# A change to a kernel

A Trainium2 kernel in raw Bass. Each change is traced through the code before it is run; then its result is given, and at the end why.

## The inputs

From the reference program:

~~~python
kernel_name = 'mk_cond_resid_d2_seqx_r8_08b205'
~~~

The reference program's inputs, by name, type and shape:

~~~text
x: float32 [128, 32, 256]
cond_2048: float32 [128, 256]
L0_cond_W_emb: float32 [256, 512]
L0_cond_b_emb: float32 [512]
L0_cond_g_norm: float32 [256]
L0_cond_W_qkv: float32 [256, 768]
L0_cond_g_q: float32 [16]
L0_cond_g_k: float32 [16]
L0_cond_W_out: float32 [256, 256]
L1_cond_W_ih: float32 [256, 768]
L1_cond_W_hh: float32 [256, 768]
L1_cond_b_ih: float32 [768]
L1_cond_b_hh: float32 [768]
~~~

## The kernel

This version passes the check below. Parts that the changes do not touch are left out, as marked.

~~~python
from contextlib import ExitStack
import concourse.bass as bass
from concourse import mybir
F32 = mybir.dt.float32
F32R = mybir.dt.float32r
ALU = mybir.AluOpType
ACT = mybir.ActivationFunctionType
AX_X = mybir.AxisListType.X
P = 128
B, T, D = 128, 32, 256
HEADS, DH = 16, 16
KC = D // P
GB = P // T
NG = B // GB
HC = HEADS // KC
PB = 32
NB = P // PB
KEY_STRIPS = ((0, 1), (1, 2), (3, 1))
BANK = 512
VW = DH + 1
RMS_EPS = 1e-6
SUM_SCALE_X = (4.0 / D) ** 0.5
SUM_SCALE_QK = (4.0 / DH) ** 0.5
LAG_QK = 3
PE_X2T, PE_V, PE_S, PE_PV, PE_QKT, PE_OUT, PE_XT, PE_QK = 11, 4, 7, 8, 5, 10, 2, 3
ACT_LN, ACT_V, ACT_X2T, ACT_QKT, ACT_EXP, ACT_SQX, ACT_SQK, ACT_OT, ACT_XN, ACT_XHAT = 1, 4, 11, 5, 7, 0, 3, 9, 2, 1
DVE_QKN, DVE_SS, DVE_OT, DVE_MAX, DVE_RCP, DVE_XMOD, DVE_RES, DVE_O, DVE_PT = 4, 3, 8, 6, 7, 1, 9, 7, 6
POOL_XN, POOL_KEYS, POOL_OT, POOL_XLO, POOL_NEWTON = 3, 6, 10, 3, 1
SP_V, SP_KEYS = 5, 6
UNROLL = 4
FIRST_INPUTS = 13
FIRST_NORMED = 4
# ... lines 33 to 38 stand in the diff
    nc: bass.Bass, x, cond, w_emb, b_emb, g_norm, w_qkv, g_q, g_k, w_out, w_ih, w_hh, b_ih, b_hh, out,
):
    ctx = ExitStack()
    with ctx:
        def sb(name, shape, dt=F32):
            return ctx.enter_context(nc.sbuf_tensor(name, shape, dt))
        def bank(name):
            return ctx.enter_context(nc.psum_tensor(name, [P, BANK], F32))
        def sem(name):
            return ctx.enter_context(nc.semaphore(name))
        ident = sb("ident", [P, P])
        stage_w = sb("stage_w", [P, KC, 3 * D])
        stage_wo = sb("stage_wo", [P, KC, D])
        w_emb_sb = sb("w_emb_sb", [P, KC, 2 * D])
        w_hh_sb = sb("w_hh_sb", [P, KC, 3 * D])
        wqkv_hi = sb("wqkv_hi", [P, KC, 3 * D], F32R)
        wqkv_lo = sb("wqkv_lo", [P, KC, 3 * D], F32R)
        wo_parts = sb("wo_parts", [P, 2, KC, D], F32R)
        wo_hi, wo_lo = wo_parts[:, 0, :, :], wo_parts[:, 1, :, :]
        pair_hi = wo_parts
        wih_hi = sb("wih_hi", [P, KC, 3 * D], F32R)
        wih_lo = sb("wih_lo", [P, KC, 3 * D], F32R)
        vec_rows = sb("vec_rows", [8, P])
        vec_cols = sb("vec_cols", [P, 8])
        bemb = vec_cols[:, 0:4]
        gnorm = vec_cols[:, 4:6]
        gq_col, gk_col = vec_cols[:, 6:7], vec_cols[:, 7:8]
        bemb1 = sb("bemb1", [P, KC])
        gqk = sb("gqk", [P, 1])
        head_rows = sb("head_rows", [P, P // DH])
        parity = sb("parity", [P, 2])
        gqk_parity = sb("gqk_parity", [P, 2])
        mod_scale = sb("mod_scale", [P, KC, NG, GB])
        mod_shift = sb("mod_shift", [P, KC, NG, GB])
        condT = sb("condT", [P, KC, B])
        h = sb("h", [P, 4, D])
        hT_hi = sb("hT_hi", [P, KC, B], F32R)
        hT_lo = sb("hT_lo", [P, KC, B], F32R)
        x2_rows = w_emb_sb[:, :, :].rearrange("p c (s d) -> p (c s) d", s=2)
        cond_sb = h[:, 3, :]
        x_in = sb("x_in", [P, NG, D + 1])
# ... lines 80 to 198 left out
        v_ready = sem("v_ready")
# ... lines 200 to 221 left out
        x2T_ps = sem("x2T_ps")
        x2T_ready = sem("x2T_ready")
# ... lines 224 to 246 left out
        def group(base, u, lag, count=NG):
            g = base + (u - lag)
            if isinstance(g, int) and not 0 <= g < count:
                return None
            return g
        def later(g, n):
            return not isinstance(g, int) or g >= n
# ... lines 254 to 265 left out
        def turn_is(base, u, number):
            return isinstance(base, int) and base + u == number
        def capped(g, n):
            return min(g + n, NG) if isinstance(g, int) else g + n
        def norm_item(base, u, lag):
            n = group(base, u, lag, NG + LAG_QK)
            return None if isinstance(n, int) and n < LAG_QK else n
        def norm_columns(n):
            return 0, (NS - 1 if isinstance(n, int) and not FIRST_NORMED <= n < NG else NS)
# ... lines 275 to 278 left out
        def pair_index(base, n):
            return (base // 4) * 2 + n if isinstance(base, int) else turn[0] * 2 + n
        def has_pair(base, n):
            return not isinstance(base, int) or base // 2 + n < T // 2
# ... lines 283 to 298 left out
        def _(sp):
# ... lines 300 to 322 left out
            def place_values(v, slot):
                sp.wait_ge(v_ready, v + 1)
                for b in range(2 if isinstance(v, int) and v in SHARED_VALUES else GB):
# ... lines 326 to 329 left out
            def place_keys(g, slot):
                sp.wait_ge(k_masked_ready, g + 1)
                strips = KEY_STRIPS[:-1] if isinstance(g, int) and g == NG - 1 else KEY_STRIPS
# ... lines 333 to 337 left out
            def body(base, u):
                if turn_is(base, u, SP_V):
                    place_values(0, 0)
                    place_values(1, 1)
                g = group(base, u, SP_KEYS)
                if g is not None:
                    place_keys(g, (u - SP_KEYS) % 2)
                if turn_is(base, u, SP_KEYS):
                    place_values(2, 2)
                v = group(base, u, SP_V)
                if v is not None and not (isinstance(v, int) and (v <= 2 or v >= NG - 3)):
                    place_values(v, (u - SP_V) % 4)
                v = group(base, u, SP_V + 1)
                if isinstance(v, int) and v >= NG - 3:
                    place_values(v, (u - SP_V - 1) % 4)
                if turn_is(base, u, SP_KEYS + 1):
# ... lines 354 to 382 left out
        def _(pool):
# ... lines 384 to 388 left out
            def mask_keys(k, slot):
# ... lines 390 to 392 left out
                if isinstance(k, int) and k == 0:
# ... lines 394 to 398 left out
            def shift(g, slot):
                pool.wait_ge(xmod_ready, g + 1)
                if isinstance(g, int) and g == 0:
# ... lines 402 to 425 left out
                    pool.wait_ge(w_ps, o - 1)
                pool.tensor_tensor(oT_lo[:, slot, :].rearrange("p (c b t) -> p b c t", c=KC, b=GB),
                                   oT[:, slot, :].rearrange("p (b c t) -> p b c t", c=KC, b=GB),
                                   oT_hi[:, slot, :].bitcast(F32).rearrange("p (c b t) -> p b c t", c=KC, b=GB),
                                   ALU.subtract).then_inc(oT_lo_ready, 1)
            def input_low_part(g, slot):
                pool.wait_ge(xn_hi_ready, g + 1)
                if later(g, 2):
                    pool.wait_ge(v_ps, g - 1)
                pool.tensor_tensor(xn_lo[:, slot, :], xn[:, slot, :], xn_hi[:, slot, :].bitcast(F32),
                                   ALU.subtract).then_inc(xn_lo_ready, 1)
            def newton(n, nslot):
                lo, hi = norm_columns(n)
                y0, a, b = rs0[:, nslot, lo:hi], newton_a[:, nslot, lo:hi], newton_b[:, nslot, lo:hi]
                pool.wait_ge(rs0_ready, n + 1)
                pool.tensor_tensor(a, y0, y0, ALU.mult).then_inc(newton_step, 1)
                pool.wait_ge(newton_step, (n - LAG_QK) * 3 + 1)
                pool.tensor_tensor(b, a, ss[:, nslot, lo:hi], ALU.mult).then_inc(newton_step, 1)
                pool.wait_ge(newton_step, (n - LAG_QK) * 3 + 2)
                pool.tensor_tensor(a, threes[:, lo:hi], b, ALU.subtract).then_inc(newton_step, 1)
                pool.wait_ge(newton_step, (n - LAG_QK) * 3 + 3)
                pool.tensor_tensor(rs[:, nslot, lo:hi], a, y0, ALU.mult).then_inc(rs_ready, 1)
            def body(base, u):
                g = group(base, u, POOL_XN)
                if g is not None:
                    shift(g, (u - POOL_XN) % 2)
                k = group(base, u, POOL_KEYS)
                if k is not None:
                    mask_keys(k, (u - POOL_KEYS) % 2)
                if turn_is(base, u, POOL_XLO + 1):
                    first_state()
                o = group(base, u, POOL_OT)
                if o is not None and not turn_is(base, u, NG - 1 + POOL_OT):
                    attention_low_part(o, (u - POOL_OT) % 2)
                g = group(base, u, POOL_XLO)
                if g is not None:
                    input_low_part(g, (u - POOL_XLO) % 2)
                n = norm_item(base, u, POOL_NEWTON)
                if n is not None:
                    newton(n, (u - POOL_NEWTON) % 2)
# ... lines 466 to 472 stand in the diff
            def state_weights(k, half):
                cols = slice(half * 3 * P, half * 3 * P + 3 * P)
                pool.wait_ge(whh_hi_ready, k + 1)
                pool.tensor_tensor(wqkv_lo[:, k, cols], w_hh_sb[:, k, cols], wqkv_hi[:, k, cols].bitcast(F32),
                                   ALU.subtract).then_inc(whh_lo_ready, 1)
            pool.memset(threes[:, :], 3.0).then_inc(threes_ready, 1)
            pool.memset(square_qk[:, :, DH:DH + 1], 4.0 * RMS_EPS).then_inc(eps_ready, 1)
            pool.memset(v_rows[:, :, :, DH:VW], 1.0).then_inc(ones_ready, 1)
            pool.memset(v_diag[:, :, :, :, :], 0.0).then_inc(ones_ready, 1)
            pool.wait_ge(threes_ready, 1)
            pool.wait_ge(ones_ready, 2)
            pool.wait_ge(qk_loaded[1], 16)
            pool.tensor_copy(wqkv_hi[:, 1, 0:2 * D], stage_w[:, 1, 0:2 * D]).then_inc(wqk_hi_ready[1], 1)
            pool.wait_ge(wqk_hi_ready[1], 1)
            pool.wait_ge(first_norm, 6)
            pool.tensor_tensor(wqkv_lo[:, 1, 0:2 * D], stage_w[:, 1, 0:2 * D], wqkv_hi[:, 1, 0:2 * D].bitcast(F32),
                               ALU.subtract).then_inc(wqk_ready, 1)
            pipeline(pool, body, NG - 1 + POOL_OT)
            pool.wait_ge(x2T_ready, NG)
            def high_pair(u, slot):
                pool.tensor_copy(pair_hi[:, slot, :, :], x2T_pair(u)).then_inc(pair_hi_ready, 1)
            def low_pair(u, slot):
                pool.wait_ge(pair_hi_ready, u + 1)
                pool.sem_inc(pair_high_seen, 1)
                pool.tensor_tensor(pair_lo[:, slot, :, :], x2T_pair(u), pair_hi[:, slot, :, :].bitcast(F32),
                                   ALU.subtract).then_inc(pair_lo_ready, 1)
            pool.wait_ge(pair_lo_ready, 1)
            high_pair(1, 1)
            low_pair(1, 1)
            def step(base, s):
                t = base + s
                for c in range(KC):
                    pool.wait_ge(z_ready[c], t + 1)
                    pool.tensor_tensor(zh[:, c, :], z_g[:, c, :], h[:, (s + 3) % 4, c * P:c * P + P],
                                       ALU.mult).then_inc(zh_ready[c], 1)
                if isinstance(t, int) and t == T - 1:
                    return
                pool.wait_ge(h_ready[0], t + 1)
                pool.wait_ge(h_ready[1], t + 1)
                pool.wait_ge(x2_loaded[s], 4 * base + 16)
# ... lines 513 to 521 left out
        def _(act):
# ... lines 523 to 558 left out
            def second_norms():
                second = slice(FIRST_PAIR, FIRST_NORMED)
                act.wait_ge(ssx_ready, FIRST_NORMED)
                act.activation(norm_first[:, 2, second], norm_first[:, 0, second], ACT.Ln).then_inc(ln_ready, LAG_QK)
                act.wait_ge(ln_ready, LAG_QK)
                act.activation(norm_first[:, 3, second], norm_first[:, 2, second], ACT.Exp, scale=-0.5)\
                   .then_inc(rs0_ready, LAG_QK)
# ... lines 566 to 574 left out
            def place_values(v, first, last):
                act.wait_ge(v_ready, v + 1)
# ... lines 577 to 608 left out
            def roots(n, nslot):
                lo, hi = norm_columns(n)
                act.wait_ge(ssqk_ready, n - LAG_QK + 1)
# ... lines 612 to 617 left out
            def values(v, slot):
# ... lines 619 to 621 left out
                act.copy(v_rows[:, slot, :, 0:DH], p_v.rearrange("p (h d) -> p h d", h=HEADS)).then_inc(v_ready, 1)
            def result(d):
                act.wait_ge(x2T_ps, d + 1)
                act.copy(x2T[:, :].rearrange("p (c t g b) -> p c t g b", c=KC, t=T, b=GB)[:, :, :, d, :],
                         p_x2T.rearrange("p (c b t) -> p c t b", c=KC, b=GB)).then_inc(x2T_ready, 1)
            def first_pair_columns():
                act.wait_ge(x2T_ready, NG - 1)
# ... lines 629 to 636 left out
            def store_results(o, slot):
                act.wait_ge(x2_ready, o + 1)
                groups = out_groups[:, bass.ds(o - 1, 2), :] if not isinstance(o, int) else out_groups[:, o - 1:o + 1, :]
                act.dma_start(groups, x2[:, slot - 1:slot + 1, :]).then_inc(x2_stored[slot // 2], 16)
            def queries_keys(g, slot):
                act.wait_ge(qkT_ps, g + 1)
                if later(g, 2):
                    act.wait_ge(k_masked_ready, g - 1)
                    act.wait_ge(s_ps, g - 1)
                act.copy(qkT[:, slot, :], p_qkT[:, :]).then_inc(qkT_ready, 1)
# ... lines 647 to 649 left out
            def input_squares(n, nslot):
                if isinstance(n, int):
# ... lines 652 to 654 left out
                        for loaded in x_loaded[FIRST_LOOPED // 4:]:
                            act.wait_ge(loaded, 16)
                act.wait_ge(ssx_ready, n)
                if later(n, LAG_QK + 2):
                    act.wait_ge(rs_ready, n - LAG_QK - 1)
                act.sem_inc(square_x_free, 1)
                act.activation(square_x[:, :], x_in[:, n, :], ACT.Square, scale=SUM_SCALE_X,
                               accum_out=ss[:, nslot, NS - 1:NS]).then_inc(ssx_ready, 1)
            def query_key_squares(g, slot):
                act.wait_ge(qk_ps, g + 1)
                if isinstance(g, int) and g == 0:
                    act.wait_ge(eps_ready, 2)
                act.activation(square_qk[:, :, 0:DH], p_qk[slot][:, :].rearrange("p (h d) -> p h d", d=DH), ACT.Square,
                               scale=SUM_SCALE_QK).then_inc(sq_ready, 1)
            def attention_high_part(g, slot):
                act.wait_ge(oT_ready, g + 1)
                if later(g, 2):
                    act.wait_ge(w_ps, g - 1)
                act.copy(oT_hi[:, slot, :].rearrange("p (c b t) -> p b c t", c=KC, b=GB),
                         oT[:, slot, :].rearrange("p (b c t) -> p b c t", c=KC, b=GB)).then_inc(oT_hi_ready, 1)
            def input_high_part(m, slot):
                act.wait_ge(xn_ready, m + 1)
                if later(m, 2):
                    act.wait_ge(v_ps, m - 1)
                act.copy(xn_hi[:, slot, :], xn[:, slot, :]).then_inc(xn_hi_ready, 1)
            def scaled_input(n, slot):
                first = isinstance(n, int) and n < FIRST_NORMED
                if first and n < FIRST_PAIR:
                    act.wait_ge(first_norm, 6)
                elif first:
                    act.wait_ge(second_norm, 4)
                else:
                    act.wait_ge(rs_ready, n - LAG_QK + 1)
                if later(n, 2):
                    act.wait_ge(xT_ps, n - 1)
                act.sem_inc(xhat_free, 1)
                act.activation(xhat[:, slot, :], x_in[:, n, 0:D], ACT.Copy,
                               scale=norm_first[:, 6, n:n + 1] if first else rs[:, slot, NS - 1:NS])\
                   .then_inc(xhat_ready, 1)
            def body(base, u):
# ... lines 695 to 700 stand in the diff
                if turn_is(base, u, NG - 1 + ACT_X2T):
                    act.wait_ge(gates_clear[1], 1)
                    set_gates(1)
# ... lines 704 to 715 stand in the diff
                    exponentials(g, (u - ACT_EXP) % 2)
                for c in range(KC):
                    if turn_is(base, u, NG + c):
                        gate_weights(c)
                n = group(base, u, ACT_SQX)
                if n is not None and later(n, FIRST_NORMED):
                    input_squares(n, (u - ACT_SQX) % 2)
                g = group(base, u, ACT_SQK)
                if g is not None:
                    query_key_squares(g, (u - ACT_SQK) % 2)
# ... lines 726 to 731 stand in the diff
                if m is not None:
                    input_high_part(m, (u - ACT_XN) % 2)
                n = group(base, u, ACT_XHAT)
                if n is not None and not turn_is(base, u, ACT_XHAT + 1):
                    scaled_input(n, (u - ACT_XHAT) % 2)
                if turn_is(base, u, ACT_XHAT):
                    shifts()
                    scaled_input(1, 1)
                    second_squares()
                for i in range(2 * KC):
                    if turn_is(base, u, GATE_LOADS + i):
                        load_gate_weights(i)
                if turn_is(base, u, ACT_XN):
                    second_norms()
                    value_weights()
                    first_state()
                for v in SHARED_VALUES:
# ... lines 749 to 755 stand in the diff
                for k in range(KC):
                    if turn_is(base, u, NG + ACT_V + k):
                        state_weights(k)
                if turn_is(base, u, NG - 3 + ACT_OT):
                    act.wait_ge(bias_ready, 1)
                    act.wait_ge(gates_clear[0], 1)
                    set_gates(0)
            pipeline(act, body, NG - 1 + ACT_X2T)
            def step(base, s):
                t = base + s
                e = s % 2
                if later(t, 1):
                    for c in range(KC):
                        act.wait_ge(hT_ps[c], t)
                        act.copy(hT_hi[:, c, :], hT_banks[c]).then_inc(hi_ready[c], 1)
                    if not (isinstance(t, int) and t == T - 1):
                        set_gates(1 - e)
                def reset_gate(c):
                    act.wait_ge(rz_ps[c], t + 1)
                    act.activation(r_g[:, c, :], rz_banks[e][:, c, 0:P], ACT.Sigmoid).then_inc(r_ready[c], 1)
                def update_gate(c):
                    act.activation(z_g[:, c, :], rz_banks[e][:, c, P:2 * P], ACT.Sigmoid).then_inc(z_ready[c], 1)
                def new_gate(c):
                    act.wait_ge(npre_ready[c], t + 1)
                    act.activation(n_g[:, c, :], npre[:, c, :], ACT.Tanh).then_inc(n_ready[c], 1)
                reset_gate(0)
                update_gate(0)
                reset_gate(1)
                new_gate(0)
                update_gate(1)
                new_gate(1)
            gru_steps(act, step)
            act.wait_ge(last_y_ready[1], 1)
            act.dma_start(out[:, T - 1, P:D], x2_rows[:, 3, P:D]).then_inc(out_done[3], 16)
        @block.vector
        def _(dve):
            dve.memset(operands[:, 0:KD], 0.0).then_inc(k_diag_clear, 1)
            dve.wait_ge(ident_ready, 1)
            dve.tensor_reduce(head_rows[:, :], ident[:, :].rearrange("p (h d) -> p h d", d=DH),
                              AX_X, ALU.add).then_inc(parity_step, 1)
# ... lines 796 to 825 left out
            def second_norms():
                second = [norm_first[:, i, FIRST_PAIR:FIRST_NORMED] for i in range(7)]
                dve.wait_ge(rs0_ready, LAG_QK)
# ... lines 829 to 856 left out
            def normalized(g, slot, nslot):
                dve.wait_ge(rs_ready, g + 1)
                if later(g, 2):
                    dve.wait_ge(qkT_ps, g - 1)
                dve.tensor_tensor(qkn[:, slot, :].rearrange("p (h d) -> p h d", d=DH),
                                  p_qk[slot][:, :].rearrange("p (h d) -> p h d", d=DH),
                                  rs[:, nslot, 0:2 * HEADS].unsqueeze(2).broadcast_to([P, 2 * HEADS, DH]),
                                  ALU.mult).then_inc(qkn_ready, 1)
# ... lines 865 to 882 left out
                dve.tensor_reduce(row_max[:, slot, :].rearrange("p (i h) -> p i h", i=2), s_heads, AX_X,
                                  ALU.max).then_inc(max_ready, 1)
            def shifted_scores(g, slot):
                dve.wait_ge(max_ready, g + 1)
                if later(g, 2):
                    dve.wait_ge(probsT_ready, g - 1)
                dve.tensor_tensor(logits[:, slot, :].rearrange("p (i h k) -> p i h k", i=2, k=T), s_heads,
                                  row_max[:, slot, :].rearrange("p (i h) -> p i h", i=2).unsqueeze(3)
                                  .broadcast_to([P, 2, HEADS // 2, T]),
                                  ALU.subtract).then_inc(logits_ready, 1)
            o_heads = p_o[:, 0:GB * HEADS // 4 * VW].rearrange("p (n f) -> p n f", f=VW)
            def reciprocals(o, slot):
                dve.wait_ge(o_ps, o + 1)
                dve.reciprocal(inv_sum[:, slot, :], o_heads[:, :, DH]).then_inc(inv_ready, 1)
            def attention_output(o, slot):
                dve.wait_ge(inv_ready, o + 1)
                dve.tensor_tensor(o_sb[:, slot, :].rearrange("p (n d) -> p n d", d=DH), o_heads[:, :, 0:DH],
                                  inv_sum[:, slot, :].unsqueeze(2).broadcast_to([P, HEADS, DH]),
                                  ALU.mult).then_inc(o_ready, 1)
            def modulated(g, slot):
                dve.wait_ge(xT_ps, g + 1)
                if isinstance(g, int) and g == 0:
                    dve.wait_ge(scale_ready, 1)
                if later(g, 2):
                    dve.wait_ge(xn_ready, g - 1)
                dve.tensor_tensor(xmod[:, slot, :].rearrange("p (c b t) -> p c b t", c=KC, b=GB),
                                  p_xT.rearrange("p (c b t) -> p c b t", c=KC, b=GB),
                                  mod_scale[:, :, g, :].unsqueeze(3).broadcast_to([P, KC, GB, T]),
                                  ALU.mult).then_inc(xmod_ready, 1)
            def residual(o, slot):
                dve.wait_ge(w_ps, o + 1)
                if later(o, 4):
                    dve.wait_ge(x2T_ps, o - 3)
                    dve.wait_ge(x2_stored[slot // 2], (o - slot) * 4)
                dve.tensor_tensor(x2[:, slot, :], p_w, x_in[:, o, 0:D], ALU.add).then_inc(x2_ready, 1)
            def probs_transposed(g, slot):
                dve.wait_ge(probs_ready, g + 1)
                if later(g, 2):
                    dve.wait_ge(o_ps, g - 1)
                dve.transpose(probsT[:, slot, :, :].rearrange("p h q -> p (h q)"), logits[:, slot, :])\
# ... lines 923 to 929 stand in the diff
                    sums_of_squares(g, u % 2)
                o = group(base, u, DVE_OT)
                if o is not None:
                    attention_transposed(o, (u - DVE_OT) % 2)
                g = group(base, u, DVE_MAX)
# ... lines 935 to 959 stand in the diff
                if turn_is(base, u, DVE_XMOD):
                    weights_and_gains()
                if turn_is(base, u, DVE_XMOD + 1):
                    second_norms()
                    value_weights()
                if turn_is(base, u, 5):
                    output_weights()
            pipeline(dve, body, NG - 1 + DVE_RES)
            def first_pair_low(columns, done):
                dve.tensor_tensor(pair_columns(pair_lo[:, 0, :, :])[:, :, :, columns],
                                  pair_columns(x2T_pair(0))[:, :, :, columns],
                                  pair_columns(pair_hi[:, 0, :, :].bitcast(F32))[:, :, :, columns],
                                  ALU.subtract).then_inc(done, 1)
            dve.wait_ge(first_pair_hi, 1)
            first_pair_low(slice(0, B - GB), first_pair_lo)
            dve.wait_ge(x2T_ready, NG)
            dve.wait_ge(pair_hi_ready, 1)
            first_pair_low(slice(B - GB, B), pair_lo_ready)
            def step(base, s):
                t = base + s
                e = s % 2
                hn, xn_gate = n_banks[e][:, 0:D], n_banks[e][:, D:2 * D]
                last = isinstance(t, int) and t == T - 1
                def cols(c):
                    return slice(c * P, c * P + P)
                def reset_state(c):
                    dve.wait_ge(r_ready[c], t + 1)
                    if c == 0:
                        dve.wait_ge(n_ps, t + 1)
                    dve.tensor_tensor(rh[:, c, :], hn[:, cols(c)], r_g[:, c, :], ALU.mult).then_inc(rh_ready[c], 1)
                def new_input(c):
                    dve.wait_ge(rh_ready[c], t + 1)
                    dve.tensor_tensor(npre[:, c, :], xn_gate[:, cols(c)], rh[:, c, :], ALU.add)\
                       .then_inc(npre_ready[c], 1)
                def kept_part(c):
                    dve.wait_ge(n_ready[c], t + 1)
                    dve.scalar_tensor_tensor(out=zn[:, c, :], in0=z_g[:, c, :], scalar=1.0, in1=n_g[:, c, :],
                                             op0=ALU.subtract, op1=ALU.mult).then_inc(zn_ready[c], 1)
                def new_state(c):
                    dve.wait_ge(zn_ready[c], t + 1)
                    dve.wait_ge(zh_ready[c], t + 1)
# ... lines 1001 to 1031 left out
        def _(pe):
# ... lines 1033 to 1086 left out
                    dst = tiles[i % len(tiles)]
                    last = pe.matmul(dst, xn_hi[:, 1, 0:P], xn_lo[:, :, :].rearrange("p s f -> p (s f)")[:, 0:dst.shape[1]],
                                     start=True, stop=True)
                return last
            def clear_gates(e):
                return unread_products([rz_banks[e][:, 0, :], rz_banks[e][:, 1, :], n_banks[e][:, :]], 3)
            def first_query_key_products():
                terms = [(xn_hi, wqkv_hi), (xn_hi, wqkv_lo), (xn_lo, wqkv_hi)]
                ready = [((xn_hi_ready, 1), (wqk_hi_ready[0], 1), (wqk_hi_ready[1], 1)), ((wqk_ready, KC),),
                         ((xn_lo_ready, 1),)]
                for i, (x_part, w_part) in enumerate(terms):
                    for signal, count in ready[i]:
                        pe.wait_ge(signal, count)
                    for c in range(KC):
                        last = pe.matmul(p_qk[0][:, :], x_part[:, 0, c * P:c * P + P], w_part[:, c, 0:2 * D],
                                         start=i + c == 0, stop=i + c == len(terms), skip_group_check=True)
                last.then_inc(qk_ps, 1)
            def query_key_products(g, slot):
                if isinstance(g, int) and g == 0:
                    first_query_key_products()
                    return
                pe.wait_ge(xn_lo_ready, g + 1)
                if later(g, 2):
                    pe.wait_ge(qkn_ready, g - 1)
                hi, lo = projection_input(slot)
                products(p_qk[slot][:, :], hi, lo, [wqkv_hi[:, c, 0:2 * D] for c in range(KC)],
                         [wqkv_lo[:, c, 0:2 * D] for c in range(KC)]).then_inc(qk_ps, 1)
            def first_value_projection():
                pe.wait_ge(wv_hi_ready, 1)
                terms = [(xn_hi, wqkv_hi), (xn_lo, wqkv_hi), (xn_hi, wqkv_lo)]
                for i, (x_part, w_part) in enumerate(terms):
                    if i == 2:
                        pe.wait_ge(wv_ready, 1)
                    for c in range(KC):
                        last = pe.matmul(p_v, x_part[:, 0, c * P:c * P + P], w_part[:, c, 2 * D:3 * D],
                                         start=i + c == 0, stop=i + c == len(terms), skip_group_check=True)
                last.then_inc(v_ps, 1)
            def value_projection(g, slot):
                if isinstance(g, int) and g == 0:
                    first_value_projection()
                    return
                if later(g, 1):
                    pe.wait_ge(v_ready, g)
                hi, lo = projection_input(slot)
                products(p_v, hi, lo, [wqkv_hi[:, c, 2 * D:3 * D] for c in range(KC)],
                         [wqkv_lo[:, c, 2 * D:3 * D] for c in range(KC)]).then_inc(v_ps, 1)
            def input_transposes(g, slot):
                pe.wait_ge(xhat_ready, g + 1)
                if later(g, 1):
                    pe.wait_ge(xmod_ready, g)
                for c in range(KC):
                    last = pe.transpose(p_xT[:, c * P:c * P + P], xhat[:, slot, c * P:c * P + P], ident[:, :])
# ... lines 1139 to 1145 stand in the diff
                    last = pe.transpose(p_x2T[:, c * P:c * P + P], x2[:, slot, c * P:c * P + P], ident[:, :])
                last.then_inc(x2T_ps, 1)
            def query_key_transposes(g, slot):
                pe.wait_ge(qkn_ready, g + 1)
                if later(g, 1):
                    pe.wait_ge(qkT_ready, g)
                for m in range(2 * KC):
                    last = pe.transpose(p_qkT[:, m * P:m * P + P], qkn[:, slot, m * P:m * P + P], ident[:, :])
                last.then_inc(qkT_ps, 1)
            def scores(g, slot):
                pe.wait_ge(k_diag_ready[slot], spread(g, slot, len(KEY_STRIPS)))
                if later(g, 1):
                    pe.wait_ge(logits_ready, g)
                pe.sem_inc(scores_clear, 1)
                for c in range(KC):
                    for b in range(GB):
                        for i in range(2):
                            rows = slice(2 * PB * i, 2 * PB * i + 2 * PB)
                            last = pe.matmul(s_tiles[i][T * b:T * b + T, c * P:c * P + P]
                                             .rearrange("p (r n k) -> p n r k", r=2, k=T),
                                             qkT[rows, slot, c * P + T * b:c * P + T * b + T],
                                             k_diag[rows, slot, :, :, GB * c + b, :], start=True, stop=True)
                last.then_inc(s_ps, 1)
            def attention_products(g, slot, place):
                pe.wait_ge(probsT_ready, g + 1)
                pe.wait_ge(v_diag_ready[place], spread_by_four(g, place, GB))
                if later(g, 1):
                    pe.wait_ge(o_ready, g)
                for hq in range(HEADS // 4):
                    for j in range(4):
                        c, e = hq // 2, hq % 2
                        head = HC * c + 2 * j + e
                        column = HC * (j // 2) + NB * c + 2 * e + (0, 1, 1, 0)[j]
                        dst = p_o[32 * j:32 * j + 32, 0:GB * HEADS // 4 * VW]\
                            .rearrange("p (b n f) -> p b n f", b=GB, f=VW)[:, :, hq, :]
                        last = pe.matmul(dst, probsT[:, slot, column, :], v_diag[:, place, :, head, :],
                                         start=True, stop=True)
                last.then_inc(o_ps, 1)
            def output_projection(g, slot):
                if isinstance(g, int) and g == NG - 1:
                    pe.wait_ge(last_low, 1)
                else:
                    pe.wait_ge(oT_lo_ready, g + 1)
                pe.wait_ge(xmod_ready, capped(g, PE_OUT - PE_XT))
                if isinstance(g, int) and g == 0:
                    pe.wait_ge(wo_ready, 1)
                if later(g, 1):
                    pe.wait_ge(x2_ready, g)
                products(p_w, [oT_hi[:, slot, c * P:c * P + P] for c in range(KC)],
                         [oT_lo[:, slot, c * P:c * P + P] for c in range(KC)],
                         [wo_hi[:, c, :] for c in range(KC)], [wo_lo[:, c, :] for c in range(KC)])\
                    .then_inc(w_ps, 1)
            def body(base, u):
# ... lines 1199 to 1216 stand in the diff
                g = group(base, u, PE_QKT)
                if g is not None and not (isinstance(g, int) and g >= NG - 2):
                    query_key_transposes(g, (u - PE_QKT) % 2)
                if turn_is(base, u, NG - 1 + PE_OUT):
                    pe.wait_ge(logits_ready, NG)
                    pe.wait_ge(o_ready, NG)
                    clear_gates(1).then_inc(gates_clear[1], 1)
                g = group(base, u, PE_OUT)
                if g is not None:
                    output_projection(g, (u - PE_OUT) % 2)
                g = group(base, u, PE_XT)
                if g is not None:
                    input_transposes(g, (u - PE_XT) % 2)
                if turn_is(base, u, PE_QK):
                    keep_busy(p_qk[1], 9)
# ... lines 1232 to 1237 stand in the diff
                if turn_is(base, u, NG + PE_QKT):
                    pe.wait_ge(qkn_ready, NG)
                    pe.wait_ge(qkT_ready, NG)
                    unread_products([rz_banks[0][:, 0, :], rz_banks[0][:, 1, :]], 3)
                    clear_gates(0).then_inc(gates_clear[0], 1)
                if turn_is(base, u, NG + 2 + PE_QKT):
                    pe.wait_ge(rz_set, 1)
                    pe.wait_ge(n_set, 1)
                    for k in range(KC):
                        pe.wait_ge(lo_ready[k], 1)
                        for block in blocks:
                            state_low(0, block, k)
                if turn_is(base, u, NG + 3 + PE_QKT):
                    state_high_terms(wqkv_hi)
                if turn_is(base, u, NG + 4 + PE_QKT):
                    pe.wait_ge(whh_lo_ready, 4)
                    state_high_terms(wqkv_lo)
            blocks = (0, "n", 1)
            def state_high_terms(weights):
                for k in range(KC):
                    for block in blocks:
                        add_product(state_block(0, block), hT_hi[:, k, :], weights, k, block)
            pipeline(pe, body, NG - 1 + PE_X2T)
            unread_products([p_xTw[:, 0:D]], 4)
            pe.wait_ge(first_pair_hi, 1)
            pe.wait_ge(pair_hi_ready, 1)
            pe.wait_ge(wih_ready, 2 * KC)
            for block in blocks:
                for k in range(KC):
                    for term in range(2):
                        input_term(0, 0, block, k, term)
            pe.wait_ge(first_pair_lo, 1)
            pe.wait_ge(pair_lo_ready, 1)
            for block, done in zip(blocks, (rz_ps[0], n_ps, rz_ps[1])):
                for k in range(KC):
                    last = input_term(0, 0, block, k, 2)
                last.then_inc(done, 1)
            def step(base, s):
                t = base + s
                e, pair_slot = s % 2, s // 2
                if isinstance(t, int) and t == 0:
# ... lines 1279 to 1329 left out
~~~

## The check

Each version is built for the chip and then run in the instruction-level simulator with its race detector on. The run must end, and the outputs must be finite and agree with the reference within bounds. A version can fail by a data race, a semaphore race, a deadlock, NaN or inf, wrong values, a read of memory that it has not written, or a refusal by the build. The simulator fills memory that was never written with NaN and refuses most reads of bytes that still belong to an earlier tile.

## Change 1, to the kernel above

~~~diff
--- before.py
+++ after.py
@@ -33,6 +33,8 @@
 FIRST_PAIR = 2
 FIRST_LOOPED = 16
 GATE_LOADS = 11
+LATE_RESULTS = range(24, 28)
+LAST_TURNS = range(34, 40)
 SHARED_VALUES = (3, 4)
 FIRST_SPREAD = 7
 def adaptive_attention_gru(
@@ -466,7 +468,7 @@
                 if turn_is(base, u, NG + 5):
                     summed_biases()
                 for i in range(2 * KC):
-                    if turn_is(base, u, NG + (1, 3, 6, 6)[i]):
+                    if turn_is(base, u, NG + (1, 5, 6, 6)[i]):
                         gate_weights(i // 2, i % 2)
                     if turn_is(base, u, NG + (5, 6, 7, 7)[i]):
                         state_weights(i // 2, i % 2)
@@ -695,6 +697,8 @@
                 n = norm_item(base, u, ACT_LN)
                 if n is not None:
                     roots(n, (u - ACT_LN) % 2)
+                if turn_is(base, u, NG - 2 + ACT_QKT):
+                    queries_keys(NG - 2, (u - ACT_QKT) % 2)
                 v = group(base, u, ACT_V)
                 if v is not None:
                     values(v, (u - ACT_V) % 4)
@@ -704,12 +708,13 @@
                     first_pair_columns()
                     last_pair_columns()
                 d = group(base, u, ACT_X2T)
-                if d is not None:
+                late_result = isinstance(d, int) and d in LATE_RESULTS
+                if d is not None and not late_result:
                     result(d)
                     if (u - ACT_X2T) % 2 == 1:
                         store_results(d, (u - ACT_X2T) % 4)
                 g = group(base, u, ACT_QKT)
-                if g is not None:
+                if g is not None and not turn_is(base, u, NG - 2 + ACT_QKT):
                     queries_keys(g, (u - ACT_QKT) % 2)
                 g = group(base, u, ACT_EXP)
                 if g is not None:
@@ -726,6 +731,10 @@
                 g = group(base, u, ACT_OT)
                 if g is not None:
                     attention_high_part(g, (u - ACT_OT) % 2)
+                if late_result:
+                    result(d)
+                    if (u - ACT_X2T) % 2 == 1:
+                        store_results(d, (u - ACT_X2T) % 4)
                 if turn_is(base, u, NG - 2 + ACT_OT):
                     act.preload_act_table(ACT.Sigmoid)
                 m = group(base, u, ACT_XN)
@@ -749,7 +758,7 @@
                     if turn_is(base, u, v + ACT_V):
                         place_values(v, 2, GB)
                 for i in range(4):
-                    if turn_is(base, u, NG + i // 2):
+                    if turn_is(base, u, GATE_LOADS + 1 + i):
                         load_bias(i)
                 if turn_is(base, u, NG - 1 + ACT_QKT):
                     last_keys()
@@ -923,7 +932,7 @@
                    .then_inc(probsT_ready, 1)
             def body(base, u):
                 g = group(base, u, DVE_QKN)
-                if g is not None:
+                if g is not None and not turn_is(base, u, NG - 1 + DVE_QKN):
                     normalized(g, (u - DVE_QKN) % 2, (u - DVE_QKN + LAG_QK) % 2)
                 g = group(base, u, DVE_SS)
                 if g is not None:
@@ -935,25 +944,30 @@
                 if g is not None:
                     maxima(g, (u - DVE_MAX) % 2)
                     shifted_scores(g, (u - DVE_MAX) % 2)
+                if turn_is(base, u, NG - 2 + DVE_QKN):
+                    normalized(NG - 1, (NG - 1) % 2, (NG - 1 + LAG_QK) % 2)
                 o = group(base, u, DVE_RCP)
                 if o is not None:
                     reciprocals(o, (u - DVE_RCP) % 2)
                 g = group(base, u, DVE_XMOD)
                 if g is not None:
                     modulated(g, (u - DVE_XMOD) % 2)
-                last_attention = turn_is(base, u, NG - 1 + DVE_O)
-                if last_attention:
-                    attention_output(NG - 1, (u - DVE_O) % 2)
+                late_residual = isinstance(base, int) and base + u in LAST_TURNS
+                g = group(base, u, DVE_PT)
+                if late_residual:
+                    attention_output(base + u - DVE_O, (u - DVE_O) % 2)
+                    if g is not None:
+                        probs_transposed(g, (u - DVE_PT) % 2)
                 o = group(base, u, DVE_RES)
                 if o is not None:
                     residual(o, (u - DVE_RES) % 4)
                 if turn_is(base, u, NG - 1 + DVE_OT):
                     last_low_part((u - DVE_OT) % 2)
                 o = group(base, u, DVE_O)
-                if o is not None and not last_attention:
+                if o is not None and not late_residual:
                     attention_output(o, (u - DVE_O) % 2)
                 g = group(base, u, DVE_PT)
-                if g is not None:
+                if g is not None and not late_residual:
                     probs_transposed(g, (u - DVE_PT) % 2)
                 if turn_is(base, u, 0):
                     modulation()
@@ -1139,7 +1153,7 @@
                 last.then_inc(xT_ps, 1)
             def result_transposes(d, slot):
                 pe.wait_ge(x2_ready, d + 1)
-                pe.wait_ge(v_ready, capped(d, PE_X2T - PE_V))
+                pe.wait_ge(v_ready, capped(d, PE_X2T - PE_V + (1 if isinstance(d, int) and d in LATE_RESULTS else 0)))
                 if later(d, 1):
                     pe.wait_ge(x2T_ready, d)
                 for c in range(KC):
@@ -1199,18 +1213,19 @@
                 if turn_is(base, u, PE_QK):
                     keep_busy(p_qk[1], 5)
                 d = group(base, u, PE_X2T)
-                if d is not None:
+                late_result = isinstance(d, int) and d in LATE_RESULTS
+                if d is not None and not late_result:
                     result_transposes(d, (u - PE_X2T) % 4)
                 g = group(base, u, PE_V)
                 if g is not None:
                     value_projection(g, (u - PE_V) % 2)
+                if turn_is(base, u, NG - 2 + PE_QKT):
+                    query_key_transposes(NG - 2, (u - PE_QKT) % 2)
+                g = group(base, u, PE_S)
+                if g is not None:
+                    scores(g, (u - PE_S) % 2)
                 if turn_is(base, u, NG - 1 + PE_QKT):
                     query_key_transposes(NG - 1, (u - PE_QKT) % 2)
-                g = group(base, u, PE_S)
-                if g is not None:
-                    scores(g, (u - PE_S) % 2)
-                if turn_is(base, u, NG - 2 + PE_QKT):
-                    query_key_transposes(NG - 2, (u - PE_QKT) % 2)
                 g = group(base, u, PE_PV)
                 if g is not None:
                     attention_products(g, (u - PE_PV) % 2, (u - PE_PV) % 4)
@@ -1232,6 +1247,8 @@
                 g = group(base, u, PE_QK)
                 if g is not None:
                     query_key_products(g, (u - PE_QK) % 2)
+                if late_result:
+                    result_transposes(d, (u - PE_X2T) % 4)
                 if turn_is(base, u, NG - 1 + PE_QKT):
                     pe.wait_ge(qkn_ready, NG - 1)
                     unread_products([rz_banks[0][:, 0, :]], 6)
~~~

### Trace

1. Hunks in order.
 - Constants: `LATE_RESULTS = range(24, 28)`, `LAST_TURNS = range(34, 40)`.
 - Pool: `gate_weights(0, 1)` goes from turn 35 to 37.
 - ACT: `queries_keys(30)` goes to the head of turn 35 (qkT, p_qkT). `result(24..27)` and its stores go behind `attention_high_part` (p_x2T, x2T_ready, x2_stored). `load_bias(i)` goes from turns 32 and 33 to turns 12 to 15.
 - DVE: `normalized(31)` goes from turn 35 to late in turn 34 (qkn, p_qk[1], rs). In turns 34 to 39 `attention_output` and `probs_transposed` go ahead of `residual` (o_sb, p_o, inv_sum, probsT).
 - PE: the v_ready count rises by one for late results. The transposes of groups 30 and 31 change place with `scores`. Late `result_transposes` go behind `query_key_products`.

2. Numbers: NG = 128/4 = 32 and KC = 2. `group` gives U - lag for turn U = base + u. Some lags are zero (`ACT_SQX`), so turns past 31 need Python integers for the bounds test to drop group 32. The new `isinstance` tests therefore hold in turns 34 to 40. DVE runs `pipeline(dve, body, NG - 1 + DVE_RES)`, whose final turn is 31 + 9 = 40, the turn of `residual(31)`.

3. Does `normalized(31)` in DVE turn 34 wait on something behind itself? It waits for rs_ready 32. That comes from Pool `newton(34)` in Pool turn 35, after ACT `roots(34)` in ACT turn 35, which waits for ssqk_ready 32. `sums_of_squares(31)` is called in DVE turn 34 before the moved call. The call also needs qkT_ps 30, from PE turn 34 with qkn_ready 30, long given. Slots: (31)%2 = 1 and (34)%2 = 0, where `newton(34)` uses (35-1)%2 = 0. They agree.

4. Before it, DVE turn 34 waits in `maxima(28)` for scores of group 28, in PE turn 35. PE turn 35 first runs `value_projection(31)` (v_ready 31, ACT turn 34) and then transposes group 30 (qkn_ready 31, from `normalized(30)` at the head of DVE turn 34; qkT_ready 30, ACT turn 34). `scores(28)` then needs logits_ready 28, from DVE turn 33. Nothing there depends on the blocked DVE call.

5. ACT turn 35: `queries_keys(30)` waits for qkT_ps 31, k_masked_ready 29 and s_ps 29. The first is PE turn 35 before scores, the last is `scores(28)`, which step 4 lets through, and the middle one is Pool turn 34. `values(31)` follows with v_ps 32. PE's `scores(28)` waits for k_diag_ready, whose keys come from group 28, not 30. This closes.

6. Late results, first trip d = 24: PE turn 35 waits for x2_ready 25 (DVE turn 33), v_ready min(24+8, 32) = 32 (ACT `values(31)`, turn 35, ahead of the late result), and x2T_ready 24 (`result(23)`, ACT turn 34). Should p_x2T share a bank with p_v, the count of 32 means that every value read has completed. The last late trip, d = 27, also caps at 32. ACT's `result(24)` waits for x2T_ps 25.

7. Store side: `residual(28)` in DVE turn 37 waits for x2T_ps 25 and x2_stored[0] at 28*4 = 112, seven stores. The seventh is pair (24, 25), issued by ACT turn 36 after `attention_high_part(27)`, which needs oT_ready 28 from DVE turn 35. No loop is seen.

8. The reordered DVE part in turn 34: `reciprocals(27)` then `attention_output(27)` with inv_ready 28, met by `reciprocals(27)`. `probs_transposed(28)` waits for probs_ready 29, from ACT turn 35 with logits_ready 29 already given. `residual(25)` then waits for w_ps 26, PE turn 35. PE reaches it after `attention_products(27)`, whose probsT_ready 28 was given in DVE turn 33. Fine.

9. The same part in the last trips. The new call is
`attention_output(base + u - DVE_O, (u - DVE_O) % 2)`
under `if late_residual:` alone, with `late_residual = isinstance(base, int) and base + u in LAST_TURNS`. It does not go through `group`, so nothing bounds its index. With DVE_O = 7: turn 34 gives 27, turn 37 gives 30, turn 38 gives 31. Does turn 39 belong to the range? `range(34, 40)` contains 39, so the call is `attention_output(32, 0)`.

10. What does that call wait for? `dve.wait_ge(inv_ready, o + 1)` becomes `inv_ready >= 33`. The increment is `.then_inc(inv_ready, 1)` in `reciprocals`, guarded by `o = group(base, u, DVE_RCP)` with DVE_RCP = 7. Turn 39 gives o = 32, outside `0 <= g < 32`, so None. The total is 32, the last in turn 38. `probs_transposed` is guarded with `if g is not None`, and turn 39 has g = 33, None; only the attention call lacks such a guard.

11. Can another engine lift inv_ready? No other printed line increments it; the omitted lines cannot be checked, though the count tracks reciprocals one for one. The old code called `attention_output` through turn 38 only, by `NG - 1 + DVE_O`. DVE therefore stops at turn 39 before `residual(30)`, so x2_ready stays at 30. PE `result_transposes(30)` in turn 41 waits for 31, x2T_ready never reaches 32, Pool stops at `pool.wait_ge(x2T_ready, NG)`, and the GRU never starts.

12. Other places. Pool turn 37 calls `gate_weights(0, 1)` (i = 1) before `state_weights(0, 1)` (i = 1, turn 38), but after `state_weights(0, 0)` (i = 0, turn 37). The body of `gate_weights` is omitted. `load_bias` at turns 12 to 15 may have another reader of its destination; those lines are left out. PE turn 36 now scores group 29 before transposing group 31; the transpose waits for qkn_ready 32 and qkT_ready 31, met by DVE turn 34 and ACT turn 35.

13. Weighing. The moved norm, keys and late results keep their waits. The unbounded group 32 in DVE turn 39 asks for a 33rd reciprocal on every schedule, which is a certain stop. A race in the omitted bias or weight buffers is only possible. The forecast is that the run hangs with DVE waiting on `inv_ready`.

Verdict before the run: it deadlocks (chance of passing: 3 in 100).

### Result

The version failed with a data race.

~~~text
PsumBankConflict: PSUM bank conflict (core 0): PE WRITE(bank1) and the earlier Activation READ(bank1) both use PSUM bank 1, partitions 0-31, and nothing orders them: the earlier instruction is Activation instruction #364 and engine PE is only synchronized with Activation instructions through #363.
Prior Instruction I-1776 : ACT TensorCopy wait:S[x2T_ps]>=24 out=[dt.float32@x2T_set+92:[[8192, 128], [128, 64], [1, 4]]] in=[dt.float32@bank1_set:[[512, 128], [128, 2], [1, 32], [32, 4]]]  update:S[x2T_ready]++1
Current Instruction I-4421 :  PE Matmult wait:S[v_ready]>=31 out=[dt.float32@bank1_set+256:[[512, 128], [1, 256]]] in=[dt.float32r@wqkv_hi_set+512:[[1536, 128], [1, 256]], dt.float32r@xn_hi_set+256:[[512, 128], [1, 128]]] start_tensor_calc=True stop_tensor_calc=False tile_size=(128, 128) tile_position=(0, 0) 
~~~

## Trying a fix

The write waiting for v_ready 31 is value_projection(31), PE turn 35; the read waiting for x2T_ps 24 is result(23), ACT turn 34. They share bank 1. values(30), which gives v_ready 31, precedes result(23), matching #363 and #364. Formerly result_transposes(24) ran ahead of the projection and supplied x2T_ready 24. The hunk `if d is not None and not late_result:` moved that call behind it. The projection itself must wait for x2T_ready 24, leaving the late transposes in place; other late trips have no projection. Separately, steps 9 to 11 find DVE turn 39 calling `attention_output(32, 0)`, which wants inv_ready 33 of 32. `LAST_TURNS` must end at turn 38, the last turn with an attention group.

~~~diff
--- before.py
+++ after.py
@@ -35,5 +35,5 @@
 GATE_LOADS = 11
 LATE_RESULTS = range(24, 28)
-LAST_TURNS = range(34, 40)
+LAST_TURNS = range(34, 39)
 SHARED_VALUES = (3, 4)
 FIRST_SPREAD = 7
@@ -1142,4 +1142,6 @@
                 if later(g, 1):
                     pe.wait_ge(v_ready, g)
+                if isinstance(g, int) and g - (PE_X2T - PE_V) in LATE_RESULTS:
+                    pe.wait_ge(x2T_ready, g - (PE_X2T - PE_V))
                 hi, lo = projection_input(slot)
                 products(p_v, hi, lo, [wqkv_hi[:, c, 2 * D:3 * D] for c in range(KC)],
~~~

For group 31 the new count is 31 - 7 = 24, given by result(23) in ACT turn 34. That read needs only PE turn 34, so no cycle arises, and bank 1 is free when the projection writes. With the range ending at 38, turn 39 falls through to the guarded calls, both None, and residual(30) proceeds. The remaining risk lies in the moved gate weights and bias loads, whose bodies and buffers are left out; it is moderate. Chance of passing: 85 in 100.

The patched version passed the check.

The run confirms that the patched version passes the whole check; it was not run on a chip. The patch cures both faults. The new wait restores, for group 31 alone, the order after `result(23)` that the projection had before the change, and so gives up only the projection's chance to start before `result(23)` ends. The late calls stay late. No run tested either hunk alone, so the turn-39 stop was never observed. No other printed place needs mending.

## Why change 1 failed

Two engines must be ordered on a shared PSUM bank and quadrant even at disjoint columns. The rule comes from the message and the Trainium skill's PSUM page, which measured a TensorE write against a ScalarE read raising `PSUM_COLLISION`, with wrong data read. A chip would be harmed whenever the two overlap; this kernel's chip timing was not run. Before the change, `pe.wait_ge(x2T_ready, d)` in the call ahead protected the projection. For the second fault: a wait for more than all increments never ends.

The trace in hindsight. Step 6 stopped short. It asked about the bank in one direction only: "Should p_x2T share a bank with p_v, the count of 32 means that every value read has completed." That orders the late transposes after the reads of values and says nothing of the projection against a read of results. Step 4 passed that projection with `v_ready` 31 alone. Step 13's "keep their waits" missed that a moved wait had also guarded the next call. The printed order in PE's and ACT's `body`, with the `capped` wait hinting at a shared bank, showed the lost edge.

Steps 9 to 11 hold by the printed counts, and the patched version removes the call that they name; the hang itself was not run. Step 13 ranked it first for being certain, but the checker meets the unordered pair in PE turn 35, before DVE turn 39.

To carry over. When a call is moved later on an in-order queue, check which following calls relied on its waits, and test a shared PSUM bank in both directions: each engine's access against the other's last access to either region.
